# A change to a kernel

A Trainium2 kernel in raw Bass. Each change is traced through the code before it is run; then its result is given, and at the end why.

## The inputs

The reference program's inputs, by name, type and shape:

~~~text
x: float32 [8, 256, 512]
ctx_1024: float32 [8, 256, 256]
fside_BxSx2_0: float32 [8, 256, 2]
g_xattn: float32 [2]
g_ffn: float32 [2]
L0_xattn_Wq: float32 [512, 512]
L0_xattn_Wkv: float32 [256, 1024]
L0_xattn_Wout: float32 [512, 512]
L0_xattn_bout: float32 [512]
L0_ffn_w_gate: float32 [16, 512]
L0_ffn_wg: float32 [16, 512, 352]
L0_ffn_wu: float32 [16, 512, 352]
L0_ffn_wd: float32 [16, 352, 512]
L0_ffn_sg: float32 [512, 704]
L0_ffn_su: float32 [512, 704]
L0_ffn_sd: float32 [704, 512]
L1_xattn_Wq: float32 [512, 512]
L1_xattn_bq: float32 [512]
L1_xattn_Wk: float32 [256, 512]
L1_xattn_bk: float32 [512]
L1_xattn_Wv: float32 [256, 512]
L1_xattn_bv: float32 [512]
L1_xattn_Wkv_dca: float32 [256, 1024]
L1_xattn_bkv_dca: float32 [1024]
L1_xattn_qn_w: float32 [32]
L1_xattn_qn_b: float32 [32]
L1_xattn_kn_w: float32 [32]
L1_xattn_kn_b: float32 [32]
L1_xattn_kn_dca_w: float32 [32]
L1_xattn_kn_dca_b: float32 [32]
L1_xattn_Wo: float32 [512, 512]
L1_xattn_bo: float32 [512]
L1_ffn_gate_w: float32 [8, 512]
L1_ffn_W: float32 [512, 512]
L1_ffn_atoms: float32 [64, 4096]
L1_ffn_expert_atom_weights: float32 [8, 64]
L1_ffn_importance: float32 [8, 4096]
L1_ffn_mask_idx: int32 [4096]
~~~

## The kernel

This version passes the check below. Parts that the changes do not touch are left out, as marked.

~~~python
from contextlib import ExitStack
import numpy as np
import concourse.bass as bass
from concourse import mybir
F32 = mybir.dt.float32
F32R = mybir.dt.float32r
BF16 = mybir.dt.bfloat16
I32 = mybir.dt.int32
U32 = mybir.dt.uint32
ALU = mybir.AluOpType
ACT = mybir.ActivationFunctionType
AX = mybir.AxisListType
P = 128
D = 512
KD = D // P
CD = 256
KC = CD // P
B = 8
S = 256
T = B * S
NT = T // P
BT = S // P
# ... lines 23 to 32 left out
    def __init__(self, filled, freed, items, before=0):
        assert items % len(filled) == 0 and before % len(filled) == 0
        self.before = before // len(filled)
# ... lines 36 to 43 left out
def semaphores(nc, ctx, prefix):
    taken = []
    def clear():
        nc.clear_and_free_semaphores(taken)
        nc.all_engine_barrier()
    ctx.callback(clear)
    def sem(name):
        taken.append(nc.alloc_semaphore(prefix + name))
        return taken[-1]
    return sem
def r32(ap):
    return ap.bitcast(F32)
# ... lines 56 to 67 left out
        eng.scalar_tensor_tensor(out=y, in0=a, scalar=1.5, in1=y, op0=ALU.add, op1=ALU.mult).then_inc(sem, c.inc())
def layer_norm_scales(eng, sem, c, x, st, w, out, tiles=slice(0, NT)):
# ... lines 70 to 73 left out
def layer_norm_scalars(eng, sem, c, st, w, out, tiles=slice(0, NT)):
# ... lines 75 to 80 left out
    eng.scalar_tensor_tensor(out=w[1], in0=w[1], scalar=0.25, in1=w[1],
                             op0=ALU.mult, op1=ALU.mult).then_inc(sem, c.inc())
    eng.wait_ge(sem, c.now)
    eng.scalar_tensor_tensor(out=w[0], in0=w[0], scalar=1.0 / D, in1=w[1],
                             op0=ALU.mult, op1=ALU.add).then_inc(sem, c.inc())
# ... lines 86 to 90 left out
    eng.scalar_tensor_tensor(out=out[:, :, 1], in0=w[2], scalar=-0.5, in1=w[3],
                             op0=ALU.mult, op1=ALU.mult).then_inc(sem, c.inc())
# ... lines 93 to 99 left out
        self.shared = sg.shape[1] // self.I
# ... lines 101 to 124 left out
def setup(nc, core, g_xattn, g_ffn):
    with ExitStack() as ctx:
        graw = ctx.enter_context(nc.sbuf_tensor("graw", [P, 4], F32))
        sem = semaphores(nc, ctx, "su_")
# ... lines 129 to 145 left out
def split_weights(nc, name, parts, raw, sync, vector, gpsimd, scalar=None):
    with ExitStack() as ctx:
        sem = semaphores(nc, ctx, name)
        loaded, hi_done, free = [sem(f"_loaded{i}") for i in range(2)], sem("_hi"), sem("_free")
# ... lines 150 to 155 left out
        def _(eng):
            for i in range(len(parts)):
# ... lines 158 to 160 left out
                if i >= 2:
                    eng.wait_ge(free, i - 1)
# ... lines 163 to 172 left out
        def _(eng):
            gpsimd[0](eng)
            for i in range(len(parts)):
                _, hi, lo, r = views(i)
                eng.wait_ge(hi_done, i + 1)
                eng.tensor_tensor(lo, r, r32(hi), ALU.subtract).then_inc(free, 1)
            eng.wait_ge(free, len(parts))
# ... lines 180 to 183 left out
def rope_tables(nc, ctx, pos, CS):
# ... lines 185 to 190 left out
    sb = lambda name, shape, dt=F32: ctx.enter_context(nc.sbuf_tensor(name, shape, dt))
# ... lines 192 to 195 left out
    sem = semaphores(nc, ctx, "rt_")
# ... lines 197 to 217 left out
        eng.scalar_tensor_tensor(out=A, in0=U, scalar=-HI, in1=A, op0=ALU.mult, op1=ALU.add).then_inc(vdone, c.inc())
        eng.wait_ge(vdone, c.now)
        eng.scalar_tensor_tensor(out=A, in0=U, scalar=-LO, in1=A, op0=ALU.mult, op1=ALU.add).then_inc(vdone, c.inc())
# ... lines 221 to 238 left out
def rope_attention(nc, core, ctx_d, pos, Wq, Wkv, Wout, bout, gate, add_column, columns_added, split):
    H, HD = 32, 16
    R = 2 * HD
    PAIRS = H // 2
    HALF = PAIRS // 2
    QUADS = H // 4
    LEAD = 2
    OH = 8
    NO = H // OH
# ... lines 248 to 250 left out
    VW = 3 * HD
    SCALE = 1.0 / HD ** 0.5
    END = B * PAIRS
    ITEMS_AT = {-15: ("X0",), -14: (("Q0", 0, 2),), -13: (("Q0", 2, 4),), -12: ("X1", "K0"), -11: (("Q1", 0, 1),),
                -10: (("Q1", 1, 3),), -9: (("Q1", 3, 4), ("K1", 0, 1)), -8: (("K1", 1, 2), "q0a"), -7: ("k0a",),
# ... lines 256 to 262 stand in the diff
    ROTATED = ("q0", "k0", "q1", "k1")
    ROTATE_AT = {-13: 0, -12: 1, -9: 2, -8: 3}
    HIGH_AT = {-12: 0, -11: 1, -8: 2, -7: 3}
    LOW_AT = {-11: 0, -10: 1, -7: 2, -6: 3}
    COLUMN_AT = {3: 0, 7: 1, 11: 2, 15: 3}
    SPLIT_AT, NRAW, NHIGH = -6, 4, 3
    def pieces(s):
# ... lines 270 to 276 stand in the diff
        return [f[1:] for f in sorted(found, key=lambda f: f[0])]
    def items(s):
        return [(b, n) for b, n, i, j in pieces(s) if j == TERMS.get(n[0], 1)]
    def due(s, table):
        return [(b, table[s - PAIRS * b]) for b in range(B) if s - PAIRS * b in table]
    number = {}
    for s_ in range(FIRST, LAST):
# ... lines 284 to 286 left out
    with ExitStack() as ctx:
        sb = lambda name, shape, dt=F32: ctx.enter_context(nc.sbuf_tensor("a_" + name, shape, dt))
        sem = semaphores(nc, ctx, "a_")
        wq, wkv, wo = sb("wq", [P, KD, D]), sb("wkv", [P, KC, 2 * D]), sb("wo", [P, KD, D])
# ... lines 291 to 293 left out
        one, ones = sb("one", [2, P]), sb("ones", [2, P], F32R)
# ... lines 295 to 299 left out
        V = [sb(f"V{i}", [P, BT, PAIRS * VW]) for i in range(2)]
        nm = sb("nm", [P, 4, 2, BT])
        den, rec = sb("den", [P, H, BT]), sb("rec", [P, H, BT])
        Pr = sb("P", [P, NP_, BT, S])
        PT = sb("PT", [P, NPT, BT, S])
        recw, recT = sb("recw", [P, 2, BT, OH, HD]), sb("recT", [P, 2, S])
        aT = [sb(f"aT{i}", [P, NO, S]) for i in range(2)]
# ... lines 307 to 309 left out
        O = ctx.enter_context(nc.psum_tensor("a_O", [P, 512], F32))
# ... lines 311 to 321 left out
        weighted_done, rec_wide, rec_turned, att_ready = [
            sem(n) for n in ("weighted_done", "rec_wide", "rec_turned", "att_ready")]
# ... lines 324 to 330 left out
        def bank(it):
            return W[number[it] % NW_]
# ... lines 333 to 336 left out
        def is_freed(eng, it):
            eng.wait_ge(We[number[it] % NW_], number[it] // NW_ + 1)
# ... lines 339 to 351 left out
        def part(n, i):
# ... lines 353 to 361 left out
        def _(eng):
# ... lines 363 to 366 left out
            def exchange(b, i):
# ... lines 368 to 370 left out
                for r in range(0, P, HD):
                    src = r + HD if r % R == 0 else r - HD
                    eng.dma_start(r32(qS[r:r + HD, quads, :]), r32(qT[src:src + HD, quads, :])).then_inc(swapped[i], 16)
# ... lines 374 to 383 left out
            def keep_piece(i):
# ... lines 385 to 388 left out
                eng.dma_start(split.parts[s, 0, 0:n, c:c + k * m],
                              r32(phigh[0:n, i % NHIGH, 0:k * m])).then_inc(phigh_out[i % NHIGH], 16)
# ... lines 391 to 397 left out
            eng.dma_start(wo[:, :, :], kview(Wout)).then_inc(wo_in, 16)
            eng.wait_ge(bias_set, 3)
            eng.dma_start(r32(bias[1:2, :]), r32(blow[:, :])).then_inc(bias_in, 16)
# ... lines 401 to 414 left out
        def _(eng):
            eng.memset(one[:, :], 1.0).then_inc(consts, 1)
# ... lines 417 to 460 left out
        def _(eng):
# ... lines 462 to 464 left out
            eng.sem_inc(all_scales, 1)
# ... lines 466 to 470 left out
            eng.tensor_copy(ones[:, :], one[:, :]).then_inc(bias_set, 1)
# ... lines 472 to 474 left out
            eng.tensor_tensor(blow[:, :], brow[:, :], r32(bias[0:1, :]), ALU.subtract).then_inc(bias_set, 1)
# ... lines 476 to 488 left out
            def rotate(b, n):
# ... lines 490 to 504 left out
                eng.sem_inc(*freed(it))
            def low_part(b, n):
                eng.wait_ge(hi_done, 4 * b + n + 1)
                eng.tensor_tensor(part(n, 1), as_part(rot[:, n % 2, :]), part(n, 0), ALU.subtract).then_inc(lo_done, 1)
            def unit(b, n):
                filled(eng, (b, n))
                until_scored(eng, b, "ab".index(n[-1]))
                eng.tensor_copy(unit_target(n), bank((b, n))[:, :].rearrange("p (g n) -> p g n", g=QUADS // 2)
                                ).then_inc(*freed((b, n)))
            def normalise(n):
                b, o = n // NO, n % NO
                eng.wait_ge(rec_turned, n + 1)
                if b >= 2:
                    filled(eng, (b - 2, "O1"))
                eng.tensor_tensor(aT[b % 2][:, o, :], O[:, 0:S], recT[:, n % 2, :], ALU.mult).then_inc(att_ready, 1)
            def add_out(b, t):
                xx = X[:, BT * b + t, :]
                filled(eng, (b, f"O{t}"))
                eng.scalar_tensor_tensor(out=xx, in0=bank((b, f"O{t}"))[:, :], scalar=gate, in1=xx,
                                         op0=ALU.mult, op1=ALU.add).then_inc(*freed((b, f"O{t}")))
            def out_stats(b, t):
# ... lines 526 to 532 stand in the diff
                    top(s + 1, 0)
                    top(s + 1, 1)
                if 0 <= s - 1 < END:
                    turned_back(s - 1)
                if 0 <= s < END:
# ... lines 538 to 543 left out
                if s % SLOTS == 2 and SLOTS < s <= END + 2:
# ... lines 545 to 547 left out
                for b, n in items(s - 1):
                    if n[0] == "O":
                        out_stats(b, int(n[1]))
                for b, n in items(s):
                    if n[0] == "O":
                        add_out(b, int(n[1]))
            for b, n in items(LAST - 1):
                if n[0] == "O":
                    out_stats(b, int(n[1]))
        @block.scalar
        def _(eng):
            def exponentials(g, j):
                i = (2 * g + j) % NP_
                h = 2 * (g % PAIRS) + j
# ... lines 562 to 572 left out
            def turned_denominators(n):
                eng.wait_ge(weighted_done, n + 1)
                ge(eng, att_ready, n - 1)
                eng.activation(recT[:, n % 2, :], O[:, S:2 * S], ACT.Copy).then_inc(rec_turned, 1)
# ... lines 577 to 583 left out
            def high_part(b, n):
# ... lines 585 to 587 left out
                eng.activation(part(n, 0).bitcast(F32R), as_part(rot[:, n % 2, :]), ACT.Copy).then_inc(hi_done, 1)
# ... lines 589 to 619 left out
        def _(eng):
            def free(it):
                ge(eng, We[number[it] % NW_], number[it] // NW_)
            def turn(it, srcs):
                free(it)
                at = 0
# ... lines 626 to 629 left out
            def product(it, terms, i, j, with_bias=False):
                if i == 0:
                    free(it)
                last = j == len(terms)
                for k in range(i, j):
                    m = eng.matmul(bank(it)[:, :], terms[k][0], terms[k][1], start=(k == 0),
                                   stop=(k == len(terms) - 1 and not with_bias))
                if last and with_bias:
                    eng.wait_ge(bias_set, 3)
                    eng.wait_ge(bias_in, 16)
                    m = eng.matmul(bank(it)[:, :], ones[:, :], bias[:, :], start=False, stop=True)
                if last:
                    m.then_inc(Wf, 1)
            def item(b, n, i0, i1):
                it = (b, n)
                tok = lambda t: slice(t * P, (t + 1) * P)
                if n[0] == "X":
                    t = int(n[1])
                    eng.wait_ge(xn_ready, BT * b + t + 1)
                    turn(it, [xn[:, t, tok(k)] for k in range(KD)])
                if n[0] == "Q":
                    t = int(n[1])
                    is_freed(eng, (b, f"X{t}"))
                    eng.wait_ge(wq_ready, 1)
                    product(it, [(xT[:, k, tok(t)], wq[:, k, :]) for k in range(KD)], i0, i1)
                if n[0] in "KV":
# ... lines 656 to 658 left out
                    product(it, [(cT[:, k, tok(t)], wkv[:, k, i * D:(i + 1) * D]) for k in range(KC)], i0, i1)
                if n[0] in "qk":
                    i, q0 = ROTATED.index(n[0:2]), QUADS // 2 * "ab".index(n[-1])
                    eng.wait_ge(lo_done, 4 * b + i + 1)
                    hl = (hlq if n[0] == "q" else hlk)[:, i // 2]
                    turn(it, [hl[:, 4 * q:4 * q + 4, :, :].rearrange("p h s e -> p (h s e)")
# ... lines 665 to 671 stand in the diff
                b, p = g // PAIRS, g % PAIRS
                if p % HALF == 0:
                    i = "ab"[p // HALF]
                    for n in ("q0" + i, "q1" + i, "k0" + i, "k1" + i):
                        is_freed(eng, (b, n))
# ... lines 677 to 679 left out
                for t in range(BT):
                    for half, q in enumerate((qT, qS)):
# ... lines 682 to 696 left out
            def weighted(n):
                b, o = n // NO, n % NO
                if o == 0:
                    is_freed(eng, (b, "V0"))
                    is_freed(eng, (b, "V1"))
                ge(eng, att_ready, n)
# ... lines 703 to 708 left out
                for k in range(BT):
                    for odd in range(2):
                        for j in range(4):
                            h = OH * o + 2 * j + odd
                            at = (h // 2) * VW + odd * HD
# ... lines 714 to 726 left out
def chosen_part(eng, sem, c, p, n, tri, gt, eq):
    a = p.unsqueeze(2).to_broadcast([P, p.shape[1], n, n])
    b = p.unsqueeze(3).to_broadcast([P, p.shape[1], n, n])
# ... lines 730 to 732 left out
    eng.tensor_tensor(eq, eq, tri.unsqueeze(1).to_broadcast([P, p.shape[1], n, n]), ALU.mult).then_inc(sem, c.inc())
    eng.tensor_tensor(gt, a, b, ALU.is_gt).then_inc(sem, c.inc())
def expert_ffn(nc, core, w_gate, split, gate, Wq, Wk, Wv, Wkv_dca, Wo, table):
    E, K, I = w_gate.shape[1], 4, split.I
    J = 3
    TAIL = I - 2 * P
    SHARED = 2
    BLOCK = P
    DENSE = SHARED * NT
    NR = (T * K + E * (BLOCK - 1)) // BLOCK
    NU = DENSE + NR
    REGION = T
    PADS = E * REGION
# ... lines 746 to 754 left out
    CENTRE = DENSE + 48
    ENTRIES, EARLY = 26, 4
    ENTRIES_BEFORE, ENTRIES_NEXT = (32, 56, 72), 40
    KEPT = 7
    SECOND = NT + KEPT
# ... lines 760 to 770 stand in the diff
            eng.wait_ge(sem, n)
    def turns(v):
        return v + 1 if v < NT else NT if v < SECOND else v + 1 - KEPT
    def row(v):
        return (turns(v) - 1) % XR
    xn_rows = nc.dram_tensor("b_xn_rows", [T + BLOCK, D], F32, kind="Internal").ap()
    y_rows = nc.dram_tensor("b_y_rows", [T + BLOCK, D], F32, kind="Internal").ap()
    core.xn_rows, core.y_rows = xn_rows, y_rows
    slots = nc.dram_tensor("b_slots", [PADS + BLOCK, 2], F32, kind="Internal").ap()
    with ExitStack() as ctx:
        sb = lambda n, shape, dt=F32: ctx.enter_context(nc.sbuf_tensor("b_" + n, shape, dt))
        sem = semaphores(nc, ctx, "b_")
# ... lines 783 to 793 left out
        mraw, mhigh = sb("mraw", [P, MROWS, ME]), sb("mhigh", [P, ME, MROWS], F32R)
        zero = r32(mhigh[:, 0:D // MROWS, :]).rearrange("p e r -> p (e r)")
# ... lines 796 to 799 left out
        late_low = nc.alloc_sbuf_tensor_at("b_late_low", [P, ME, MROWS], F32, offset=nc.sbuf_base - 4 * GT * E * E)
        early_low = ysb[:, 0:ME * MROWS // D, :].rearrange("p a d -> p (a d)").rearrange("p (e r) -> p e r", e=ME)
# ... lines 802 to 872 left out
        def _(eng):
# ... lines 874 to 893 left out
            def routed_ready(s):
                loaded(eng, s)
                eng.sem_inc(routed_in, 1)
# ... lines 897 to 907 left out
            def entries(r):
                ge(eng, entry_in[r % ENT], 16 * (r // ENT))
                at = eng.value_load(plan_i[0:1, 2, r:r + 1], min_val=0, max_val=PADS)
                eng.dma_start(entry[:, r, :], slots[bass.ds(at, BLOCK), :]).then_inc(entry_in[r % ENT], 16)
# ... lines 912 to 978 left out
        def _(eng):
            for i in range(NW):
                for w in (wh, wl):
                    eng.memset(r32(w[:, i, GATE + UP + 2 * D:RAW]), 0.0).then_inc(cleared, 1)
# ... lines 983 to 1016 left out
            def add_rows(v):
                r = v - DENSE
                if r:
                    prior = eng.value_load(plan_i[0:1, 3, r:r + 1], min_val=16, max_val=16 * NR)
                    eng.wait_ge(y_sent[1 - r % 2], prior)
                    eng.sem_inc(others_added, 1)
# ... lines 1023 to 1044 left out
        def _(eng):
            def turn_tokens(v):
# ... lines 1047 to 1050 left out
                else:
                    eng.wait_ge(x_got[row(v)], 16 * ((v - DENSE) // XR + 1))
# ... lines 1053 to 1149 left out
        def _(eng):
            def copy_out(v):
                r = v - DENSE
                if r == 0:
                    eng.wait_ge(y_free, DENSE)
                    eng.wait_ge(low_out, 16 * MDENSE)
# ... lines 1156 to 1189 left out
            def keep_high(i):
                eng.wait_ge(mhigh_done, 2 * (i + 1))
                eng.dma_start(kept(0, i), r32(mhigh[:, :, :])).then_inc(high_out, 16)
# ... lines 1193 to 1225 left out
            eng.wait_ge(high_out, 16 * MAPS)
            eng.wait_ge(low_out, 16 * MAPS)
        @block.vector
        def _(eng):
# ... lines 1230 to 1242 left out
            def tokens_low(v):
# ... lines 1244 to 1247 left out
                eng.tensor_tensor(low.rearrange("p k n -> p (k n)"), XT[:, :],
                                  r32(high).rearrange("p k n -> p (k n)"), ALU.subtract).then_inc(x_lo, 1)
            def acts_low(v):
                eng.wait_ge(a_hi, v + 1)
                ge(eng, y_done, v - 1)
                eng.tensor_tensor(al[:, v % 2, :], AT[:, 0:J * P], r32(ah[:, v % 2, :]), ALU.subtract).then_inc(a_lo, 1)
            def map_low(i, h):
# ... lines 1255 to 1257 left out
                eng.tensor_tensor(mlow(i)[:, :, rows], mraw[:, rows, :].rearrange("p r e -> p e r"),
                                  r32(mhigh[:, :, rows]), ALU.subtract).then_inc(mlow_done, 1)
# ... lines 1260 to 1314 left out
            def places(g):
# ... lines 1316 to 1330 left out
                eng.sem_inc(counts_used, 1)
                eng.sem_inc(ent_ready, 1)
            def make_plan():
# ... lines 1334 to 1346 left out
                eng.tensor_scalar(end_i[:, :], end[0:1, :], float(DENSE), None, ALU.add).then_inc(vseq, c.inc())
# ... lines 1348 to 1444 left out
def normed_attention(nc, core, weights, ctx_d, bq, bk, bv, bkv_dca, qn_w, qn_b, kn_w, kn_b,
                     kn_dca_w, kn_dca_b, bo_d, gate):
    H, HD = 16, 32
# ... lines 1448 to 1451 left out
    PAIRS = H // 2
    HALF = PAIRS // 2
    LEAD = 2
    QH = 4
    NQ = H // QH
    NP_, NPT = 6, 6
    NW_ = 3
    SCALE = 1.0 / HD ** 0.5
    END = B * PAIRS
# ... lines 1461 to 1472 stand in the diff
    NORMED = ("q0", "q1", "k1", "k0")
    SQUARED_AT = {-15: 0, -14: 1, -13: 2, -12: 3}
    SUMMED_AT = {-14: 0, -13: 1, -12: 2, -11: 3}
# ... lines 1476 to 1478 left out
    def items(s):
        found = []
        for b in range(B):
            for at, named in ITEMS_AT.items():
                if b < B - 1 or at < PAIRS:
                    found += [(b, n) for n in named if at + PAIRS * b - EARLIER.get((b, n), 0) == s]
            if b == B - 1:
                found += [(b, n) for n in LAST_AT.get(s - PAIRS * b, ())]
        found += [(0, n) for n in DCA_AT.get(s, ())]
        return [i for i in found if i[1][0] in "qk"] + [i for i in found if i[1][0] not in "qk"]
    def due(s, table):
        return [(b, table[s - PAIRS * b]) for b in range(B) if s - PAIRS * b in table]
    number = {}
    for s_ in range(FIRST, LAST):
        for it_ in items(s_):
            number[it_] = len(number)
# ... lines 1495 to 1500 stand in the diff
        mean = sb("mean", [4, 2 * H])
        bias = sb("bias", [P, 4, D], F32R)
        main_row = sb("main_row", [4, BT + 1, P])
# ... lines 1504 to 1513 left out
        q4, k4 = [sb(n, [P, 2, PAIRS, S], F32R) for n in ("q4", "k4")]
# ... lines 1515 to 1518 left out
        Pr = sb("P", [P, NP_, BT, S])
# ... lines 1520 to 1524 left out
        aT = [sb(f"aT{i}", [P, NQ, S]) for i in range(2)]
# ... lines 1526 to 1528 left out
        O = ctx.enter_context(nc.psum_tensor("c_O", [P, 512], F32))
# ... lines 1530 to 1544 left out
        weighted_done, rec_wide, rec_turned, att_ready = [
            sem(n) for n in ("weighted_done", "rec_wide", "rec_turned", "att_ready")]
        x_kept = sem("x_kept")
        core.x_rows = nc.dram_tensor("c_x_rows", [NT * P, D], F32, kind="Internal").ap()
        block = ctx.enter_context(nc.Block())
        X = core.Xa
        def bank(it):
            return W[number[it] % NW_]
# ... lines 1553 to 1556 left out
        def is_freed(eng, it):
            eng.wait_ge(We[number[it] % NW_], number[it] // NW_ + 1)
# ... lines 1559 to 1572 left out
        def part(n, i):
# ... lines 1574 to 1580 left out
        def _(eng):
            def context(b):
                if b >= 2:
                    filled(eng, (b - 2, "V0"))
# ... lines 1585 to 1587 left out
            def keep_sums(b):
                for t in range(BT):
                    is_freed(eng, (b, f"O{t}"))
                eng.dma_start(core.x_rows[b * S:(b + 1) * S, :].rearrange("(t p) d -> p t d", p=P),
                              X[:, BT * b:BT * (b + 1), :]).then_inc(x_kept, 16)
            def spread_out(b, n, i):
                for t in range(BT):
                    is_freed(eng, (b, f"{n}{t}" + "ab"[i]))
                until_scored(eng, b, i)
                pairs = slice(HALF * i, HALF * (i + 1))
                for j in range(2 if (b, n, i) != (0, "k", 0) else 1):
                    if n == "q":
                        for r in (0, R):
                            eng.dma_start(r32(q4[r:r + R, j, pairs, :]),
                                          r32(qT[R * j:R * (j + 1), :, :])).then_inc(copied["q"], 16)
                    else:
                        for r in range(0, P, HD):
# ... lines 1605 to 1610 stand in the diff
                eng.dma_start(cen[MT:P, 2, :], dca[DCA * b:DCA * (b + 1), 0, :]).then_inc(dca_k_in, 16)
            def dca_values(b):
                ge(eng, weighted_done, NQ * (b - 1))
                is_freed(eng, (0, "F"))
# ... lines 1615 to 1617 left out
            for b in range(B):
# ... lines 1619 to 1622 left out
            for r, src, kind in pieces:
                eng.dma_start(brow[r:r + 2, kind, :], src.partition_broadcast(2)).then_inc(rows_in, 16)
            for half, b_ in enumerate((bk, bv)):
# ... lines 1626 to 1631 left out
            for b in range(2, B):
                eng.dma_start(X[:, BT * b:BT * (b + 1), :], kept(b)).then_inc(x_rest, 16)
            for c, (a, b_) in enumerate(((qn_w, qn_b), (kn_w, kn_b))):
                for i, v in enumerate((a, b_)):
                    eng.dma_start(lnc[:, c, i, :], v.partition_broadcast(P)).then_inc(ln_in, 16)
            for i, (v, d) in enumerate(((kn_w, kn_dca_w), (kn_b, kn_dca_b))):
                eng.dma_start(lnc[0:MT, 2, i, :], v.partition_broadcast(MT)).then_inc(ln_in, 16)
                eng.dma_start(lnc[MT:P, 2, i, :], d.partition_broadcast(DCA)).then_inc(ln_in, 16)
            for s in range(FIRST, LAST):
                for b in range(B):
                    if b and s == (SECOND_CONTEXT if b == 1 else PAIRS * b + CONTEXT):
                        context(b)
                for b, n in items(s):
                    if n == "K1":
                        dca_keys(b)
                    if n == "V1":
# ... lines 1648 to 1653 stand in the diff
            eng.wait_ge(x_kept, 16 * (B - 1))
        @block.gpsimd
        def _(eng):
# ... lines 1657 to 1660 left out
            eng.memset(r32(flags[:, :, :]), 0.0).then_inc(consts, 1)
            eng.memset(r32(bias[:, :, :]), 0.0).then_inc(consts, 1)
# ... lines 1663 to 1722 left out
        def _(eng):
# ... lines 1724 to 1739 left out
            eng.sem_inc(first_scales, 1)
            one = lambda i: core.ident[0:4, i:i + 1]
            eng.scalar_tensor_tensor(out=low_row[:, :], in0=one(1), scalar=-1.0, in1=one(3),
                                     op0=ALU.mult, op1=ALU.subtract).then_inc(vseq, c.inc())
            eng.tensor_tensor(second_row[:, :], one(2), one(3), ALU.add).then_inc(vseq, c.inc())
# ... lines 1745 to 1759 left out
            eng.sem_inc(all_scales, 1)
# ... lines 1761 to 1790 left out
            def over_spread(b):
# ... lines 1792 to 1797 left out
                eng.sem_inc(spread, 1)
# ... lines 1799 to 1810 left out
            def low_part(b, n):
                eng.wait_ge(hi_done, 4 * b + n + 1)
                eng.tensor_tensor(part(n, 1), as_part(cen[:, n, :]), part(n, 0), ALU.subtract).then_inc(lo_done, 1)
            def unit(b, n):
                filled(eng, (b, n))
                until_copied(eng, n, halves(b, "ab".index(n[-1])))
                eng.tensor_copy(unit_target(n), bank((b, n))[:, :].rearrange("p (g n) -> p g n", g=HALF)
                                ).then_inc(*freed((b, n)))
            def normalise(n):
                b, q = n // NQ, n % NQ
                eng.wait_ge(rec_turned, n + 1)
                if b >= 2:
                    filled(eng, (b - 2, "O1"))
                eng.tensor_tensor(aT[b % 2][:, q, :], O[:, 0:S], recT[:, n % 2, :], ALU.mult).then_inc(att_ready, 1)
            def add_out(b, t):
                xx = X[:, BT * b + t, :]
                filled(eng, (b, f"O{t}"))
                eng.scalar_tensor_tensor(out=xx, in0=bank((b, f"O{t}"))[:, :], scalar=gate, in1=xx,
                                         op0=ALU.mult, op1=ALU.add).then_inc(*freed((b, f"O{t}")))
            def out_stats(b, t):
# ... lines 1831 to 1837 stand in the diff
                    top(s + 1, 0)
                    top(s + 1, 1)
                if 0 <= s - 1 < END:
# ... lines 1841 to 1844 left out
                if s % 2 == 0 and 4 <= s <= END + 2:
# ... lines 1846 to 1848 left out
                for b in range(B):
                    if s - PAIRS * b == SPREAD:
# ... lines 1851 to 1856 left out
                if s in STATS_AT:
                    eng.wait_ge(x_rest, 16 * (B - 2))
                    for t in range(STATS_AT[s], STATS_AT[s] + 4):
                        eng.bn_stats(st[:, t, :], X[:, t, :]).then_inc(vseq, c.inc())
                if s == SCALES:
# ... lines 1862 to 1864 left out
                    eng.sem_inc(all_scales, 1)
                for b, n in items(s - 1):
                    if n[0] == "O":
# ... lines 1868 to 1877 left out
        def _(eng):
# ... lines 1879 to 1897 left out
            def turned_denominators(n):
                eng.wait_ge(weighted_done, n + 1)
                ge(eng, att_ready, n - 1)
                eng.activation(recT[:, n % 2, :], O[:, S:2 * S], ACT.Copy).then_inc(rec_turned, 1)
            def dca_rows(n):
                filled(eng, (0, n))
                eng.activation(dca[:, "EF".index(n), :], bank((0, n))[:, :], ACT.Copy).then_inc(*freed((0, n)))
# ... lines 1905 to 1911 left out
            def deviations(b, n):
# ... lines 1913 to 1916 left out
                eng.activation(cen[0:rows, i, :], bank((b, n))[0:rows, :], ACT.Copy).then_inc(cen_done, 1)
                eng.wait_ge(cen_done, 4 * b + i + 1)
                eng.sem_inc(We[number[b, n] % NW_], 1)
            def high_part(b, n):
# ... lines 1921 to 1924 left out
                eng.activation(part(n, 0).bitcast(F32R), as_part(cen[:, n, :]), ACT.Copy).then_inc(hi_done, 1)
# ... lines 1926 to 1930 left out
            def second_keys():
                for t in range(BT):
                    is_freed(eng, (0, f"k{t}a"))
                for r in range(0, P, HD):
                    src = R + (HD if r >= R else 0)
                    eng.dma_start(r32(k4[r:r + HD, 1, 0:HALF, :]), r32(kT[src:src + HD, :, :])).then_inc(copied["k"], 16)
# ... lines 1937 to 1942 left out
            for s in range(FIRST, LAST):
                if 0 <= s - 1 < END:
                    turned_back(s - 1)
                if 0 <= s + 1 < END:
                    exponentials(s + 1, 0)
                    exponentials(s + 1, 1)
                if s % 2 == 0 and 4 <= s <= END + 2:
# ... lines 1950 to 1966 left out
        def _(eng):
            def free(it):
                ge(eng, We[number[it] % NW_], number[it] // NW_)
            def turn(it, srcs):
                free(it)
                at = 0
                for s_ in srcs:
# ... lines 1974 to 1985 stand in the diff
                return wkv[:, k, :].rearrange("p (h s e) -> p s h e", s=2, e=HD)[:, i]
            def item(b, n):
                it = (b, n)
                tok = lambda t: slice(t * P, (t + 1) * P)
                if n[0] == "X":
                    t = int(n[1])
                    eng.wait_ge(xn_ready, BT * b + t + 1)
                    turn(it, [xn[:, t, tok(k)] for k in range(KD)])
                if n[0] == "Q":
                    t = int(n[1])
                    is_freed(eng, (b, f"X{t}"))
                    product(it, [(xT[:, k, tok(t)], wq[:, k, :]) for k in range(KD)], 0, 0)
                if n[0] in "EF":
                    i = "EF".index(n)
                    eng.wait_ge(dctx_in, 16 * B)
                    product(it, [(dcT[:, k, :], wdc[:, k, i * D:(i + 1) * D]) for k in range(KC)], DCA_TILE, 1 + i)
                if n[0] in "KV":
                    t, i = int(n[1]), "KV".index(n[0])
                    eng.wait_ge(ctx_loaded[b % 2], 16 * (b // 2 + 1))
                    product(it, [(cT[b % 2][:, k, tok(t)], side(k, i)) for k in range(KC)], t, 1 + i)
# ... lines 2006 to 2013 left out
                    turn(it, [hlk[:, i - 2, 2 * p:2 * p + 2, :, :].rearrange("p h s e -> p (h s e)")
                              for p in range(p0, p0 + HALF)])
# ... lines 2016 to 2022 stand in the diff
                    for n in "qk":
                        until_copied(eng, n, halves(b, p // HALF) + 1)
# ... lines 2025 to 2040 left out
            def weighted(n):
                b, q = n // NQ, n % NQ
                o = O
                if q == 0:
                    is_freed(eng, (b, "V0"))
                    is_freed(eng, (b, "V1"))
                    eng.wait_ge(dca_v_in, 16 * (b + 1))
                ge(eng, att_ready, n)
# ... lines 2049 to 2057 left out
                        m = eng.matmul(o[HD * j:HD * (j + 1), 0:S], V[b % 2][:, k, h * HD:(h + 1) * HD],
                                       PT[:, (QH * n + j) % NPT, k, :], start=(k == 0), stop=(k == BT - 1))
                m.then_inc(weighted_done, 1)
# ... lines 2061 to 2066 stand in the diff
                    turn_exponentials(s)
                if 0 <= s + LEAD < END:
                    scores(s + LEAD)
def add_column(eng, core, table, scattered, c):
    if c:
        eng.wait_ge(scattered, 16 * c)
    eng.indirect_dma_start(out=table, out_offset=bass.IndirectOffsetOnAxis(ap=core.place_rows[:, c:c + 1], axis=0),
                           in_=core.place_sums[:, c, :], in_offset=None, compute_op=ALU.add).then_inc(scattered, 16)
def scatter_tables(nc, core, x, W, atoms, eaw, importance, mask_idx, table):
    E, A = eaw.shape
    NS = mask_idx.shape[0]
    C = NS // P
    H = D
    NP = 3
    NW = 512
    with ExitStack() as ctx:
        sb = lambda n, shape, dt=F32: ctx.enter_context(nc.sbuf_tensor("st_" + n, shape, dt))
        sem = semaphores(nc, ctx, "st_")
# ... lines 2085 to 2117 left out
        def _(eng):
# ... lines 2119 to 2128 left out
            eng.dma_start(table[H * H:H * H + NS, :].rearrange("(p r) e -> p (r e)", p=P), zeros[:, :]).then_inc(zeroed, 16)
# ... lines 2130 to 2252 left out
def routed_maps(nc, core, gate_w, table, out):
    E, K = gate_w.shape[1], 2
    BLOCK = P
    NR = (T * K + E * (BLOCK - 1)) // BLOCK
    PICKS = K * NT
    GT = 4
    NG = NT // GT
    RING, WIDE = 6, 8
    AHEAD = 4
    HOME = NT - BT
# ... lines 2263 to 2269 stand in the diff
    assert NR <= 64 and BLOCK == P
    def ge(eng, sem, n):
        if n > 0:
            eng.wait_ge(sem, n)
    xn_rows = core.xn_rows
    y_rows = nc.dram_tensor("d_y_rows", [K * T + NR * BLOCK, D], F32, kind="Internal").ap()
    with ExitStack() as ctx:
        sb = lambda n, shape, dt=F32: ctx.enter_context(nc.sbuf_tensor("d_" + n, shape, dt))
# ... lines 2278 to 2283 stand in the diff
        Ml = [Ml03[:, 0], Ml12[:, 0], Ml12[:, 1], Ml03[:, 1]]
        lnsc, lw = core.lnsc, sb("lw", [P, 5, NT])
        xg = core.Xa[:, 0:RING, :]
        xs = sb("xs", [P, BT, D])
        xT = sb("xT", [P, WIDE, KD, P])
        xT_at = nc.sbuf_base - 4 * WIDE * D
        codes = shared("codes", [P, PICKS, CODES, NR], BF16, xT_at)
        place = shared("place", [P, PICKS, BLOCK], BF16, xT_at + 4 * 4 * D)
        unit_parts = shared("unit_parts", [P, 2, 2, KD, P], F32R, xT_at)
        back = shared("back", [P, GT, D], F32, xT_at + 4 * 4 * D)
# ... lines 2294 to 2303 left out
        first_i, first = sb("first_i", [P, E], I32), sb("first", [P, E])
# ... lines 2305 to 2313 left out
        at, at_k, at_i = sb("at", [P, NT, E]), sb("at_k", [P, PICKS]), sb("at_i", [P, PICKS], I32)
# ... lines 2315 to 2336 left out
        gw_in, maps_in, maps_ready = sem("gw_in"), [sem(f"maps_in{e}") for e in range(E)], sem("maps_ready")
# ... lines 2338 to 2364 left out
        def sums_of(t):
            for first, n, a in SUMS:
                if first <= t < first + n:
                    return a[:, t - first, :]
            return core.Xa[:, t, :]
        @block.sync
# ... lines 2371 to 2378 stand in the diff
            eng.dma_start(gwT[:, :, 0:E], gate_w.rearrange("(k p) e -> p k e", p=P)).then_inc(gw_in, 16)
            maps_of(0)
# ... lines 2381 to 2391 stand in the diff
            eng.wait_ge(y_done, SUMS_AFTER)
            for first, n, a in SUMS:
                eng.dma_start(a, core.x_rows[first * P:(first + n) * P, :].rearrange("(t p) d -> p t d", p=P)
# ... lines 2395 to 2449 left out
        def _(eng):
# ... lines 2451 to 2502 left out
            def maps(r):
                e = eng.value_load(plan_i[0:1, 0, r:r + 1], min_val=0, max_val=E - 1)
                if r < FIRST_LOADED:
                    needed = eng.value_load(plan_i[0:1, 1, r:r + 1], min_val=1, max_val=E)
                    eng.wait_ge(maps_ready, needed)
                if r == FIRST_LOADED:
                    eng.wait_ge(maps_ready, E)
# ... lines 2510 to 2573 left out
        def _(eng):
# ... lines 2575 to 2606 left out
            def places():
# ... lines 2608 to 2621 left out
                eng.tensor_tensor(sel[:, :, :, :], oh[:, :, :, :],
                                  at[:, :, :].unsqueeze(1).to_broadcast([P, K, NT, E]), ALU.mult).then_inc(vseq, c.inc())
# ... lines 2624 to 2659 left out
            def make_plan():
# ... lines 2661 to 2670 left out
                eng.sem_inc(plan_known, 1)
# ... lines 2672 to 2715 left out
            eng.tensor_copy(first[:, :], first_i[:, :]).then_inc(vseq, c.inc())
# ... lines 2717 to 2742 left out
def program(nc, x, ctx_1024, fside_BxSx2_0, g_xattn, g_ffn, *args):
    attn0, ffn0, attn1, ffn1, out = args[0:4], args[4:11], args[11:27], args[27:33], args[33]
    gate_w, W, atoms, atom_weights, importance, mask_idx = ffn1
    core = Core()
    core.maps = nc.dram_tensor("maps", [2, atom_weights.shape[0], P, KD, D], F32, kind="Internal").ap()
    table = nc.dram_tensor("table", [D * D + mask_idx.shape[0], atom_weights.shape[0]], F32, kind="Internal").ap()
    with ExitStack() as ctx:
        core.X = ctx.enter_context(nc.sbuf_tensor("X", [P, NT, D], F32))
        core.X_at = nc.sbuf_base - 4 * NT * D
        core.ident = ctx.enter_context(nc.sbuf_tensor("ident", [P, P], F32))
        core.gates = ctx.enter_context(nc.sbuf_tensor("gates", [P, 4], F32))
        core.st = ctx.enter_context(nc.sbuf_tensor("st", [P, NT, 6], F32))
        core.lnsc = ctx.enter_context(nc.sbuf_tensor("lnsc", [P, NT, 2], F32))
        setup(nc, core, g_xattn, g_ffn)
        with ExitStack() as c2:
            places = mask_idx.shape[0] // P
            core.place_sums = c2.enter_context(nc.sbuf_tensor("place_sums", [P, places, atom_weights.shape[0]], F32))
            core.place_rows = c2.enter_context(nc.sbuf_tensor("place_rows", [P, places], U32))
            scattered = semaphores(nc, c2, "")("scattered")
            scatter_tables(nc, core, x, W, atoms, atom_weights, importance, mask_idx, table)
            split = Split(nc, *ffn0[1:])
# ... lines 2764 to 2769 stand in the diff
        core.Xa_at = nc.sbuf_base - 4 * NT * D
        normed_attention(nc, core, core.X, ctx_1024, bq, bk, bv, bkv_dca, *norms, bo, core.gates[:, 1:2])
        routed_maps(nc, core, gate_w, table, out)
# ... lines 2773 to 2778 left out
def kernel(**inputs):
# ... lines 2780 to 2783 left out
    for name in _INS:
# ... lines 2785 to 2791 left out
        args.append(nc.dram_tensor(f"in_{name}", a.shape, mybir.dt.from_np(a.dtype), kind="ExternalInput").ap())
    out = nc.dram_tensor("out", (B, S, D), F32, kind="ExternalOutput").ap()
# ... lines 2794 to 2796 left out
~~~

## The check

Each version is built for the chip and then run in the instruction-level simulator with its race detector on. The run must end, and the outputs must be finite and agree with the reference within bounds. A version can fail by a data race, a semaphore race, a deadlock, NaN or inf, wrong values, a read of memory that it has not written, or a refusal by the build. The simulator fills memory that was never written with NaN and refuses most reads of bytes that still belong to an earlier tile.

## Change 1, to the kernel above

~~~diff
--- before.py
+++ after.py
@@ -256,7 +256,9 @@
                 -6: ("V0",), -5: ("q1a", "V1"), -4: ("k1a",), -2: ("q0b",), -1: ("q1b",), 0: ("k0b",),
                 2: ("k1b",), 28: (("O0", 0, 1),), 29: (("O0", 1, 2),), 30: (("O0", 2, 4),),
                 31: (("O1", 0, 2),), 32: (("O1", 2, 4),)}
-    LAST_AT = {19: ("O0",), 20: ("O1",)}
+    LAST_BUT_ONE_AT = {20: (("O0", 0, 2),), 21: (("O0", 2, 4),), 22: (("O1", 0, 2),), 23: (("O1", 2, 4),)}
+    LAST_AT = {8: (("O0", 0, 1), ("O1", 0, 1)), 12: (("O0", 1, 2), ("O1", 1, 2)), 16: (("O0", 2, 3), ("O1", 2, 3)),
+               19: (("O0", 3, 4), ("O1", 3, 4))}
     TERMS = {"Q": KD, "K": KC, "V": KC, "O": KD}
     FIRST, LAST = -21, END + 5
     TOKENS, CONTEXT = -21, -20
@@ -270,7 +272,8 @@
         found = []
         for b in range(B):
             at = s - PAIRS * b
-            named = ITEMS_AT.get(at, ()) if b < B - 1 or at < PAIRS else LAST_AT.get(at, ())
+            table = ITEMS_AT if b < B - 2 or at < min(LAST_AT) else LAST_BUT_ONE_AT if b < B - 1 else LAST_AT
+            named = table.get(at, ())
             for n in named:
                 n, i, j = (n, 0, TERMS.get(n[0], 1)) if isinstance(n, str) else n
                 found.append((0 if i else 1 if n[0] in "qk" else 2, b, n, i, j))
@@ -526,7 +529,7 @@
                 is_freed(eng, (b, f"O{t}"))
                 eng.bn_stats(core.st[:, BT * b + t, :], X[:, BT * b + t, :]).then_inc(vseq, c.inc())
             for s in range(FIRST, LAST):
-                if s == LAST - 2:
+                if s == LAST - 4:
                     eng.wait_ge(vseq, c.now)
                     layer_norm_scalars(eng, vseq, c, core.st, llw, core.lnsc, slice(0, NT - BT))
                 if 0 <= s + 1 < END:
@@ -665,7 +668,7 @@
                               for q in range(q0, q0 + QUADS // 2)])
                 if n[0] == "O":
                     t = int(n[1])
-                    eng.wait_ge(att_ready, NO * (b + 1))
+                    eng.wait_ge(att_ready, NO * b + i1)
                     eng.wait_ge(wo_in, 16)
                     product(it, [(aT[b % 2][:, k, tok(t)], wo[:, k, :]) for k in range(KD)], i0, i1, with_bias=True)
             def scores(g):
@@ -760,11 +763,10 @@
     ME, MROWS, MHALF = table.shape[1], 128, 64
     MP = D // MROWS
     MAPS = KD * MP
-    MDENSE, DENSE_STEP, MSTEP = 4, 8, 6
-    MAP_AT = {2 + DENSE_STEP * i if i < MDENSE else DENSE + 2 + MSTEP * (i - MDENSE): i for i in range(MAPS)}
+    MDENSE, MSENT = 1, DENSE - 3
+    MAP_AT = {2 if i < MDENSE else MSENT + (NU - 6 - MSENT) * (i - 1) // (MAPS - 2): i for i in range(MAPS)}
     HALF_AT = {u + h: (i, h) for u, i in MAP_AT.items() for h in range(MROWS // MHALF)}
     assert len(HALF_AT) == 2 * MAPS and max(MAP_AT) + 3 <= NU and MROWS == 2 * MHALF
-    assert 2 + DENSE_STEP * (MDENSE - 1) + 3 < DENSE
     assert split.shared == SHARED and 0 < TAIL <= P and K == 4 and NR <= P
     def ge(eng, sem, n):
         if n > 0:
@@ -1461,12 +1463,15 @@
     ITEMS_AT = {-17: ("X0", "X1"), -16: ("Q0",), -15: ("Q1",), -14: ("K1",), -13: ("K0",),
                 -6: ("q0a", "q1a"), -5: ("k1a",), -4: ("k0a", "V1"), -2: ("q0b", "q1b"),
                 -1: ("k1b", "V0"), 0: ("k0b",), 13: ("O0",), 14: ("O1",)}
-    LAST_AT = {11: ("O0",), 12: ("O1",)}
+    LAST_AT = {11: ("O0", "O1")}
+    LAST_TERMS_AT = {8: (0, 2), 10: (2, 3)}
+    LAST_TERMS = 3
     DCA_AT = {-16: ("E",), -15: ("F",)}
     DCA_TILE = 2
     EARLIER = {(0, "k1a"): 1, (0, "k0a"): 1, (1, "X0"): 3, (1, "X1"): 3}
     COPIES = {"q": 4, "k": 8}
     FIRST, LAST = -20, END + 5
+    ME, EARLY = core.maps.shape[1], (1, 2)
     TOKENS, CONTEXT, SPREAD = -20, -16, -11
     SECOND_CONTEXT, SECOND_TOKENS = -16, -11
     STATS_AT, SCALES = {-14: 4, -13: 8, -6: 12}, -6
@@ -1495,6 +1500,9 @@
     with ExitStack() as ctx:
         sb = lambda name, shape, dt=F32: ctx.enter_context(nc.sbuf_tensor("c_" + name, shape, dt))
         sem = semaphores(nc, ctx, "c_")
+        core.early_at = nc.sbuf_base + 4 * EARLY[0] * ME * D
+        early_high = nc.alloc_sbuf_tensor_at("c_early_high", [P, len(EARLY), ME, D], F32, offset=core.early_at)
+        early_low = nc.alloc_sbuf_tensor_at("c_early_low", [P, ME, D], F32, offset=core.X_at)
         wq, wo = weights[:, 0:4, :], weights[:, 12:16, :]
         wkv, wdc = [weights[:, i:i + 4, :].rearrange("p (k s) d -> p k (s d)", k=KC) for i in (4, 8)]
         lnsc, st, llw = sb("lnsc", [P, NT, 2]), sb("st", [P, NT, 6]), sb("llw", [P, 5, NT])
@@ -1605,6 +1613,13 @@
                             src = R * j + (HD if r >= R else 0)
                             eng.dma_start(r32(k4[r:r + HD, j, pairs, :]),
                                           r32(kT[src:src + HD, :, :])).then_inc(copied["k"], 16)
+            def early_maps():
+                for n in ("V0", "V1", "k0b", "k1b", "q0b", "q1b"):
+                    is_freed(eng, (B - 1, n))
+                side_of = lambda part, k: core.maps[part, :, :, k, :].rearrange("e p n -> p e n")
+                eng.dma_start(early_low[:, :, :], side_of(1, 0)).then_inc(core.early_in, 16)
+                for i, k in enumerate(EARLY):
+                    eng.dma_start(early_high[:, i, :, :], side_of(0, k)).then_inc(core.early_in, 16)
             def dca_keys(b):
                 ge(eng, lo_done, 4 * (b - 1) + 3)
                 is_freed(eng, (0, "E"))
@@ -1648,6 +1663,8 @@
                         dca_values(b)
                     if n[0:2] in ("q1", "k0"):
                         spread_out(b, n[0], "ab".index(n[-1]))
+                if s == END - PAIRS + 1:
+                    early_maps()
                 for b, n in items(s - 1):
                     if n == "O1" and b < B - 1:
                         keep_sums(b)
@@ -1831,7 +1848,7 @@
                 is_freed(eng, (b, f"O{t}"))
                 eng.bn_stats(core.st[:, BT * b + t, :], X[:, BT * b + t, :]).then_inc(vseq, c.inc())
             for s in range(FIRST, LAST):
-                if s == LAST - 2:
+                if s == LAST - 4:
                     eng.wait_ge(vseq, c.now)
                     layer_norm_scalars(eng, vseq, c, core.st, llw, core.lnsc, slice(0, NT - BT))
                 if 0 <= s + 1 < END:
@@ -1974,12 +1991,12 @@
                     m = eng.transpose(bank(it)[:, at:at + P], s_, core.ident[:, :])
                     at += P
                 m.then_inc(Wf, 1)
-            def product(it, terms, tile, kind):
-                free(it)
-                n = 0
-                for lhs, rhs in terms:
-                    eng.matmul(bank(it)[:, :], lhs, rhs, start=(n == 0), stop=False)
-                    n += 1
+            def product(it, terms, tile, kind, done=0):
+                if not done:
+                    free(it)
+                for n, (lhs, rhs) in enumerate(terms):
+                    if n >= done:
+                        eng.matmul(bank(it)[:, :], lhs, rhs, start=(n == 0), stop=False)
                 eng.wait_ge(bias_set, 3)
                 eng.matmul(bank(it)[:, :], flags[:, tile, :], bias[:, kind, :], start=False, stop=True).then_inc(Wf, 1)
             def side(k, i):
@@ -2016,7 +2033,17 @@
                 if n[0] == "O":
                     t = int(n[1])
                     eng.wait_ge(att_ready, NQ * (b + 1))
-                    product(it, [(aT[b % 2][:, k, tok(t)], wo[:, k, :]) for k in range(KD)], 0, 3)
+                    product(it, out_terms(b, t), 0, 3, LAST_TERMS if b == B - 1 else 0)
+            def out_terms(b, t):
+                return [(aT[b % 2][:, k, t * P:(t + 1) * P], wo[:, k, :]) for k in range(KD)]
+            def begin_last(t, first, last):
+                it = (B - 1, f"O{t}")
+                if first == 0:
+                    free(it)
+                eng.wait_ge(att_ready, NQ * (B - 1) + last)
+                for k, (lhs, rhs) in enumerate(out_terms(B - 1, t)):
+                    if first <= k < last:
+                        eng.matmul(bank(it)[:, :], lhs, rhs, start=(k == 0), stop=False)
             def scores(g):
                 b, p = g // PAIRS, g % PAIRS
                 if p % HALF == 0:
@@ -2061,6 +2088,9 @@
             for s in range(FIRST, LAST):
                 for b, n in items(s):
                     item(b, n)
+                if s - PAIRS * (B - 1) in LAST_TERMS_AT:
+                    for t in range(BT):
+                        begin_last(t, *LAST_TERMS_AT[s - PAIRS * (B - 1)])
                 if s % 2 == 1 and 3 <= s <= END + 1:
                     weighted((s - 3) // 2)
                 if 0 <= s < END:
@@ -2263,7 +2293,7 @@
     COLS = 32
     CHUNK = PICKS // 4
     FIRST_LOADED = 8
-    LOADS = 4
+    LOADS, IN_FLIGHT = 4, 3
     SUMS_AFTER = 12
     CONSTS = 14
     CODES, PARTS = 2, 3
@@ -2278,6 +2308,7 @@
         sem = semaphores(nc, ctx, "d_")
         shared = lambda n, shape, dt, at: nc.alloc_sbuf_tensor_at("d_" + n, shape, dt, offset=at)
         Mh = sb("Mh", [P, KD, E, D], F32R)
+        assert core.early_at == nc.sbuf_base - 4 * 3 * E * D
         chosen = shared("chosen", [P, E * KD, D], F32, nc.sbuf_base - 4 * E * KD * D)
         Ml12 = sb("Ml12", [P, 2, E, D], F32R)
         Ml03 = shared("Ml03", [P, 2, E, D], F32R, core.X_at)
@@ -2371,8 +2402,8 @@
         def _(eng):
             def maps_of(e):
                 one = lambda part, k, n: core.maps[part, e, :, k:k + n, :]
-                eng.dma_start(r32(Mh[:, :, e, :]), one(0, 0, KD)).then_inc(maps_in[e], 16)
-                eng.dma_start(r32(Ml03[:, 0, e, :]), one(1, 0, 1).rearrange("p k n -> p (k n)")).then_inc(maps_in[e], 16)
+                for k in (0, 3):
+                    eng.dma_start(r32(Mh[:, k, e, :]), one(0, k, 1).rearrange("p k n -> p (k n)")).then_inc(maps_in[e], 16)
                 eng.dma_start(r32(Ml12[:, :, e, :]), one(1, 1, 2)).then_inc(maps_in[e], 16)
                 eng.dma_start(r32(Ml03[:, 1, e, :]), one(1, 3, 1).rearrange("p k n -> p (k n)")).then_inc(maps_in[e], 16)
             eng.wait_ge(gw_cleared, 1)
@@ -2381,11 +2412,13 @@
             for t in range(NT):
                 eng.wait_ge(xn_ready, t + 1)
                 eng.dma_start(xn_rows[t * P:(t + 1) * P, :], normal(t)).then_inc(xn_kept, 16)
-            for e in range(1, E):
-                maps_of(e)
-            for e in range(E):
-                eng.wait_ge(maps_in[e], 16 * LOADS)
-                eng.sem_inc(maps_ready, 1)
+            eng.wait_ge(core.early_in, 3 * 16)
+            for e in range(1, E + IN_FLIGHT):
+                if e < E:
+                    maps_of(e)
+                if e >= IN_FLIGHT:
+                    eng.wait_ge(maps_in[e - IN_FLIGHT], 16 * LOADS)
+                    eng.sem_inc(maps_ready, 1)
             eng.wait_ge(turned, NT)
             eng.wait_ge(xn_kept, 16 * NT)
             eng.wait_ge(entry_done, 1)
@@ -2764,6 +2797,7 @@
             rope_attention(nc, core, ctx_1024, fside_BxSx2_0, *attn0, core.gates[:, 0:1],
                            lambda eng, c: add_column(eng, core, table, scattered, c),
                            lambda eng: eng.wait_ge(scattered, 16 * places), split)
+        core.early_in = semaphores(nc, ctx, "")("early_in")
         Wq, bq, Wk, bk, Wv, bv, Wkv_dca, bkv_dca, *norms, Wo, bo = attn1
         expert_ffn(nc, core, ffn0[0], split, core.gates[:, 2:3], Wq, Wk, Wv, Wkv_dca, Wo, table)
         core.Xa = ctx.enter_context(nc.sbuf_tensor("Xa", [P, NT, D], F32))
~~~

### Trace

1. The diff, hunk by hunk.
- rope_attention: new LAST_BUT_ONE_AT and a split LAST_AT for the "O" products.
- pieces: selects the table by b and `at < min(LAST_AT)`; this touches `number` and the W banks.
- Vector: layer_norm_scalars moves to LAST-4.
- O product: waits for `att_ready` at NO*b+i1.
- expert_ffn: MDENSE=1, new MAP_AT, one assert removed; touches `low_out`.
- normed_attention: LAST_AT, LAST_TERMS_AT, ME, EARLY.
- early_high and early_low are placed by offset.
- early_maps: three DMAs on `core.early_in`, called at s=END-PAIRS+1.
- Vector: scalars at LAST-4.
- product gains `done`; begin_last is added and called.
- routed_maps: IN_FLIGHT, an address assert, a shorter maps_of, a wait on early_in.
- program: allocates early_in.

2. pieces in rope (PAIRS=16, END=128, LAST=133). min(LAST_AT)=8.
- For b=6 and b=7, ITEMS_AT keys run up to 2 and then jump to 28. All keys up to 2 are below 8, so nothing but the O entries is replaced.
- b=5: O0 at s=108..110, O1 at 111, 112.
- b=6: O0 at 116, 117; O1 at 118, 119.
- b=7: O0 and O1 at 120, 124, 128, 131.
- `items` keeps only pieces with j==TERMS, so it lists b=7's O0 and O1 together at s=131.

3. Are the W banks free at the first piece? `free(it)` waits for We[number%NW] >= number//NW, so the previous item on that bank must be released.
- Order near the end, each item at its last piece: (5,O0) at 110, then (7,q1b) at 111, (7,k0b) and (5,O1) at 112, (7,k1b) at 114, (6,O0) at 117, (6,O1) at 119, (7,O0) and (7,O1) at 131.
- At s=120 the tensor engine frees the banks of (7,O0) and (7,O1). Their predecessors were all completed on the tensor queue by s=119.
- `add_out` for (6,O1) runs at vector step 119 and needs only `filled`. No item falls between 120 and 131, so both banks stay with their groups.
- (6,O0) starts at 116 after (7,k1b) at 114; (6,O1) starts at 118 after (6,O0) completes at 117. No two open groups share a bank.
- Wf increments come at the last pieces, in the same order as `number`.

4. Does `att_ready >= NO*b+i1` come in time? NO=4. normalise runs when `s % SLOTS == 2`. SLOTS is left out; with 32 values of n over 128 steps it works out to 4.
- The last call, at s=END+2=130, is n=31, so normalise(n) runs at s=4n+6.
- b=7: piece (0,1) at 120 needs 29, meaning n=28, at s=118. Piece (1,2) at 124 needs n=29, at 122. Piece (2,3) at 128 needs n=30, at 126. Piece (3,4) at 131 needs n=31, at 130.
- Each comes from an earlier step, and term k reads aT[:,k], written by n=4b+k.
- b=6: i1=2 needs 26 and i1=4 needs 28 (n=27 at s=114), both before 116.
- For b<6 the wait is lower than before where i1 is below 4, but it still covers the terms below i1.
- The write into aT[1] by b=7 waits for `filled(5,"O1")`, filled at 112, before 118. These waits hold.

5. Scalars at LAST-4=129 in rope read st for tiles 0..13. out_stats(6,1) runs at step 120, and `wait_ge(vseq, c.now)` covers it. The write to core.lnsc only moves two steps earlier.

6. expert_ffn. DENSE=32, MAPS=16, MSENT=29.
- i=0 is at 2, i=1 at 29, i=15 at NU-6. NU=32+NR, NR>=64, so the spacing is at least 61/14, about 4. HALF_AT has 32 distinct keys, and NU-6+3<=NU.
- `early_low` lies over ysb. copy_out at r==0 waits for `low_out >= 16*MDENSE`=16.
- Map 1 now has its halves at units 29 and 30, inside the dense phase. Can its low_out DMA also meet that 16, or can it write late_low while those bytes are still in use?
- keep_high is issued on the same engine as copy_out. The name MSENT=DENSE-3 places the send three units later, at 32.
- mlow, the low_out increments and the users of late_low's bytes are left out, so no finding is drawn from them.

7. normed_attention (PAIRS=8, END=64, LAST=69, NW_=3; b=7 base 56).
- Items near the end: (7,k0b) at 56, (6,O0) at 61, (6,O1) at 62, (7,O0) and (7,O1) at 67.
- With three banks, (7,O0) follows (7,k0b) and (7,O1) follows (6,O0).
- begin_last at s=64 frees both. The first was released by `unit`, the second by add_out at 61.
- normalise runs at even s up to 66 with n=31 last, so s=2n+4. begin_last at 64 waits for 30 (n=29 at 62). At 66 it waits for 31 (n=30 at 64). The item at 67 waits for 32 (n=31 at 66).
- weighted(n) is issued at odd s=2n+3: n=29 at 61, n=30 at 63, n=31 at 65. Each precedes the wait it serves on the tensor queue.
- Flags: k=0 has start, k=1 and k=2 accumulate, product with done=3 issues k=3 and then the bias matmul with stop. The Trainium skill's page "PSUM — Partial Sum Buffer" warns that a second start in the same bank × quadrant clears a group's bits; each group here has its own bank.
- Scalars at 65: out_stats(6,1) runs at 63, and the vseq wait covers it.

8. Addresses. `core.X_at = sbuf_base - 4*NT*D` is taken after the allocation, so the base grows upward.
- Let b0 be the base after Xa. early_at = b0+4*ME*D.
- In routed_maps Mh starts at b0, and the base becomes b0+16*E*D. Minus 12*E*D gives b0+4*E*D, which matches when ME==E. Both come from the expert count of ffn1.
- early_high therefore covers Mh[:,1:3], and maps_of now loads k=0 and k=3 only.
- early_low at X_at covers Ml03[:,0]. maps_of still issues 2+1+1=4 DMAs, equal to LOADS.

9. What do the early DMAs overwrite at s=57?
- early_low covers the start of `weights`. Ml03 holds 2*E rows within 16, so E<=8. With E=8 it covers wq and wkv, rows 0..7, and leaves wo at 12..16 alone.
- Readers are the Q, K and V products of b=7. V0 and V1 are waited for directly. Q and K precede the freed q/k items through lo_done.
- early_high overlays normed_attention's own buffers from b0+16 KiB to b0+48 KiB at E=8. lnsc, st and llw take about 0.8 KiB and lie below that range.
- `bias` is still read by the O products at 61..67. It is 8 KiB and is allocated just after `mean`, so its position depends on two printed-out lines not visible here.
- The allocations that fix which buffers fall in the range are left out. The is_freed list names the projection and turning items, whose inputs are dead after s=56.

10. early_in receives three increments of 16 and is waited for at the full 48, a single unambiguous value.
- The early DMAs write Mh[:,1:3] and Ml03[:,0].
- `maps_ready` is raised only after the wait of 48, which orders the matmul readers in `maps`.
- `chosen` aliases all of Mh; its users are left out.
- Is the name a problem? The bytes are written as c_early_high and read as d_Mh at the same address. This is raw Bass with tensors placed by offset, and the bytes are written before the read. How the simulator treats the alias is not shown.

11. IN_FLIGHT loop: e runs 1..E+2. The waits cover maps 0..E-1, each after its load is issued, and maps_ready reaches E.

12. Weighing. Every printed count, bank and wait closes in steps 2 to 5, 7, 8 and 11. The riskiest new access is the early_high DMA over live attention buffers. It is ordered by `is_freed(eng, (B - 1, n))`, and its readers by `wait_ge(core.early_in, 3 * 16)`. What remains open is a data race on an unseen buffer in that range or on late_low, and a refused aliased read; both are possible and neither follows from a printed line. The forecast is a pass.

Verdict before the run: it passes the check (chance of passing: 62 in 100).

### Result

The version read memory that it had not written, or went out of bounds.

~~~text
RuntimeError: Attempt to read data for sbuf tensor d_Ml03_38642 (id: 177) accessed memory that's potentially conflicting with
  - c_early_low_31366 (line 1505, 
~~~

## Trying a fix

The message, cut after `line 1505, `, refuses a read through `d_Ml03` because those bytes belong to `c_early_low`, the tensor that the change places at `core.X_at` on line 1505. `early_maps` writes map part (1, 0) through that name. `maps_of` no longer loads `Ml03[:, 0]`, so the first half of `d_Ml03` is never written under the name by which it is read, though its bytes are there. `wait_ge(core.early_in, 3 * 16)` orders the data but does not change the owner. Step 10 of the trace left this open. The same slip is printed for `c_early_high`, which lies over `Mh[:, 1:3]`. A repair must write and read through one tensor. Making both tensors in `normed_attention` and passing them on in `core` keeps the early loads; reloading would undo them.

~~~diff
--- before.py
+++ after.py
@@ -1502,6 +1502,6 @@
         sem = semaphores(nc, ctx, "c_")
         core.early_at = nc.sbuf_base + 4 * EARLY[0] * ME * D
-        early_high = nc.alloc_sbuf_tensor_at("c_early_high", [P, len(EARLY), ME, D], F32, offset=core.early_at)
-        early_low = nc.alloc_sbuf_tensor_at("c_early_low", [P, ME, D], F32, offset=core.X_at)
+        core.Mh = nc.alloc_sbuf_tensor_at("d_Mh", [P, KD, ME, D], F32R, offset=nc.sbuf_base)
+        core.Ml03 = nc.alloc_sbuf_tensor_at("d_Ml03", [P, 2, ME, D], F32R, offset=core.X_at)
         wq, wo = weights[:, 0:4, :], weights[:, 12:16, :]
         wkv, wdc = [weights[:, i:i + 4, :].rearrange("p (k s) d -> p k (s d)", k=KC) for i in (4, 8)]
@@ -1618,7 +1618,7 @@
                     is_freed(eng, (B - 1, n))
                 side_of = lambda part, k: core.maps[part, :, :, k, :].rearrange("e p n -> p e n")
-                eng.dma_start(early_low[:, :, :], side_of(1, 0)).then_inc(core.early_in, 16)
-                for i, k in enumerate(EARLY):
-                    eng.dma_start(early_high[:, i, :, :], side_of(0, k)).then_inc(core.early_in, 16)
+                eng.dma_start(r32(core.Ml03[:, 0, :, :]), side_of(1, 0)).then_inc(core.early_in, 16)
+                for k in EARLY:
+                    eng.dma_start(r32(core.Mh[:, k, :, :]), side_of(0, k)).then_inc(core.early_in, 16)
             def dca_keys(b):
                 ge(eng, lo_done, 4 * (b - 1) + 3)
@@ -2308,9 +2308,10 @@
         sem = semaphores(nc, ctx, "d_")
         shared = lambda n, shape, dt, at: nc.alloc_sbuf_tensor_at("d_" + n, shape, dt, offset=at)
-        Mh = sb("Mh", [P, KD, E, D], F32R)
+        sb("Mh_room", [P, KD, E, D], F32R)
+        Mh = core.Mh
         assert core.early_at == nc.sbuf_base - 4 * 3 * E * D
         chosen = shared("chosen", [P, E * KD, D], F32, nc.sbuf_base - 4 * E * KD * D)
         Ml12 = sb("Ml12", [P, 2, E, D], F32R)
-        Ml03 = shared("Ml03", [P, 2, E, D], F32R, core.X_at)
+        Ml03 = core.Ml03
         Ml = [Ml03[:, 0], Ml12[:, 0], Ml12[:, 1], Ml03[:, 1]]
         lnsc, lw = core.lnsc, sb("lw", [P, 5, NT])
~~~

Early and late loads now write `core.Mh` and `core.Ml03`, which the later reads also name, so both halves have one owner. `Mh_room` keeps every later offset, and the address assert still ties it to `core.Mh`. The DMAs touch the same bytes and raise `early_in` by the same 48. The refused read came after the attention phase, which is some evidence that its buffers were dead. A hidden race or an unexpected rule for placed tensors remains; a pass is likelier. Chance of passing: 80 in 100.

The patched version passed the check.

The run confirms that one tensor for writing and reading ends the refusal, and that no second fault appeared in this check; the patched version was not run on a chip. The patch only quiets the check: sources, addresses, waits and counts stay as they were, and the early loads are kept. The hunk for `core.Mh` was not tested alone, so its need is not proven.

## Why change 1 failed

The deciding rule comes from the check's description: the simulator "refuses most reads of bytes that still belong to an earlier tile", and a tensor placed by offset owns the bytes that were written through it. In the original kernel `Ml03` also overlay `core.X`, but `maps_of` rewrote both halves under its own name before they were read.

By the printed lines only the checker objects: the same bytes land at the same addresses, and `wait_ge(core.early_in, 3 * 16)` precedes `maps_ready`. Most of the buffers under `early_high` are allocated and used in lines left out, so for them this rests on the patched run, in which the race detector reported nothing.

The trace in hindsight. Step 10 reached the place and let it go: "the bytes are written before the read. How the simulator treats the alias is not shown." The first half is true; the last sentence is false, since the check's description states the refusal. The step's question about names raised only `d_Mh`, not `d_Ml03`. Step 8 had already placed `early_low`, a separate tensor, over `Ml03[:,0]`, and the diff shows that the removed `maps_of` line was that half's only printed writer. Step 12 was therefore wrong that the refusal does not follow "from a printed line".

The races that step 12 left open did not show: the patched version keeps those DMAs, addresses and waits.

Two small slips change no result. In step 3, at s=112 `(5,O1)` completes before `(7,k0b)`, because a piece with nonzero `i` sorts first, and the list omits `(7,q0b)`, which follows `(5,O0)` at s=110. In step 9 the position of `bias` is visible: `lnsc`, `st`, `llw` and `mean` come directly before it and take about 1 KiB, so at E=8 its 8 KiB end below the range of `early_high`.

To carry over. When a load moves to an earlier phase through a new `alloc_sbuf_tensor_at` tensor, check that the later reader uses the same tensor handle or rewrites those bytes under its own name. A matching offset and a correct wait do not satisfy this simulator.
